# Attention stage: the opening of the tile pipeline on the scalar, vector and tensor engines, with tile 1's scores moved ahead of tile 0's softmax

A Trainium2 kernel in raw Bass, reviewed for correctness before it was run.

## The reference

~~~python
import numpy as np
import jax
import jax.numpy as jnp
def _softmax(x, axis=-1):
    return jax.nn.softmax(x, axis=axis)
def _gelu(x):
    return jax.nn.gelu(x, approximate=True)
def _silu(x):
    return jax.nn.silu(x)
def _sigmoid(x):
    return jax.nn.sigmoid(x)
def _layernorm(x, axis=-1, eps=1e-05):
    m = jnp.mean(x, axis=axis, keepdims=True)
    v = jnp.var(x, axis=axis, keepdims=True)
    return (x - m) / jnp.sqrt(v + eps)
def _scatter_add(tgt, idx, src, axis=0):
    return tgt.at[idx].add(src)
def _segment_sum(src, seg, n):
    return jax.ops.segment_sum(src, seg, n)
kernel_name = 'mk_xattn_ffn_d1_seqx_r2_2a6144'
def setup_inputs(seed: int=0):
    np.random.seed(seed)
    _w = jnp.asarray
    def _rec_inputs():
        import jax
        import jax.numpy as jnp
        _rk = jax.random.key(seed)
        x = 0.0002417 + 0.9998 * jax.random.normal(jax.random.fold_in(_rk, 1), (1, 4096, 512), jnp.float32)
        _lenS = 4096 - jax.random.randint(jax.random.fold_in(_rk, 7), (1,), 0, max(1, 4096 // 4) + 1, jnp.int32)
        _lenS2 = 3202 - jax.random.randint(jax.random.fold_in(_rk, 8), (1,), 0, max(1, 3202 // 4) + 1, jnp.int32)
        _ctx_1024P = jax.random.normal(jax.random.fold_in(_rk, 11), (1, 16, 512), jnp.float32)
        _ctx_1024c = jax.random.dirichlet(jax.random.fold_in(_rk, 511), 0.3 * jnp.ones((16,), jnp.float32), (1, 3202))
        _ctx_1024t = jnp.einsum('bsk,bkd->bsd', _ctx_1024c, _ctx_1024P)
        _ctx_1024t = _ctx_1024t * jax.lax.rsqrt(jnp.mean(jnp.square(_ctx_1024t)) + 1e-12) * 0.953939
        ctx_1024 = 7.22013e-05 + 1.00017 * (_ctx_1024t + 0.3 * jax.random.normal(jax.random.fold_in(_rk, 611), (1, 3202, 512), jnp.float32))
        return (x, ctx_1024)
    x, ctx_1024 = _rec_inputs()
    def _L0_xattn_setup():
        import jax, jax.numpy as jnp
        import numpy as np
        D_MODEL = 512
        B, S = (4, 1024)
        key = jax.random.key(seed)
        ks = jax.random.split(key, 10)
        s = 1.0 / np.sqrt(D_MODEL)
        return {'k': jax.random.normal(ks[0], (B, S, D_MODEL), jnp.float32), 'v': jax.random.normal(ks[1], (B, S, D_MODEL), jnp.float32), 'q': jax.random.normal(ks[2], (B, S, D_MODEL), jnp.float32), 'Wk': jax.random.normal(ks[3], (D_MODEL, D_MODEL), jnp.float32) * s, 'Wv': jax.random.normal(ks[4], (D_MODEL, D_MODEL), jnp.float32) * s, 'bv': jnp.zeros((D_MODEL,), jnp.float32), 'Wq': jax.random.normal(ks[5], (D_MODEL, D_MODEL), jnp.float32) * s, 'bq': jnp.zeros((D_MODEL,), jnp.float32), 'Wo': jax.random.normal(ks[6], (D_MODEL, D_MODEL), jnp.float32) * s, 'bo': jnp.zeros((D_MODEL,), jnp.float32)}
    _L0_xattn_all = _L0_xattn_setup()
    _L0_xattn_in = {k: v for k, v in _L0_xattn_all.items() if k in ('Wk', 'Wv', 'bv', 'Wq', 'bq', 'Wo', 'bo')}
    del _L0_xattn_all
    def _L0_ffn_setup():
        import jax, jax.numpy as jnp
        import numpy as np
        E = 16
        K = 2
        LOAD = 1.0
        def _dispatch(xb, pb, cap):
            T, C = xb.shape
            top_k_probs, ei = jax.lax.top_k(pb, K)
            flat = ei.swapaxes(0, 1).ravel()
            one_hot = jax.nn.one_hot(flat, E, dtype=jnp.int32)
            pos = jnp.cumsum(one_hot, axis=0) * one_hot
            pos = pos.reshape(K, T, E).swapaxes(0, 1)
            pos = jnp.max(pos, axis=-1) - 1
            ei2 = flat.reshape(K, T).swapaxes(0, 1)
            xr = jnp.repeat(xb, K, axis=0)
            buf = jnp.zeros((E, cap, C), xb.dtype)
            buf = buf.at[ei2.ravel(), pos.ravel()].set(xr, mode='drop')
            return (top_k_probs, pos, ei2, buf)
        def _collect(eo_b, ei_b, pos_b, tk_b):
            out = eo_b[ei_b, pos_b]
            return jnp.sum(tk_b[..., None] * out, axis=1)
        key = jax.random.key(seed)
        k1, k2, k3, k4, k5 = jax.random.split(key, 5)
        B, T, C, H = (8, 2048, 512, 256)
        n_layer = 12
        x = jax.random.normal(k1, (B, T, C), dtype=jnp.float32)
        w_router = jax.random.normal(k2, (C, E), dtype=jnp.float32) * 0.02
        w_fc = jax.random.normal(k3, (E, C, H), dtype=jnp.float32) * 0.02
        w_gate = jax.random.normal(k4, (E, C, H), dtype=jnp.float32) * 0.02
        w_proj = jax.random.normal(k5, (E, H, C), dtype=jnp.float32) * (0.02 * (2 * n_layer) ** (-0.5))
        return {'x': x, 'w_router': w_router, 'w_fc': w_fc, 'w_gate': w_gate, 'w_proj': w_proj}
    _L0_ffn_all = _L0_ffn_setup()
    _L0_ffn_in = {k: v for k, v in _L0_ffn_all.items() if k in ('w_router', 'w_fc', 'w_gate', 'w_proj')}
    del _L0_ffn_all
    return {'x': x, 'ctx_1024': ctx_1024, 'L0_xattn_Wk': _L0_xattn_in['Wk'], 'L0_xattn_Wv': _L0_xattn_in['Wv'], 'L0_xattn_bv': _L0_xattn_in['bv'], 'L0_xattn_Wq': _L0_xattn_in['Wq'], 'L0_xattn_bq': _L0_xattn_in['bq'], 'L0_xattn_Wo': _L0_xattn_in['Wo'], 'L0_xattn_bo': _L0_xattn_in['bo'], 'L0_ffn_w_router': _L0_ffn_in['w_router'], 'L0_ffn_w_fc': _L0_ffn_in['w_fc'], 'L0_ffn_w_gate': _L0_ffn_in['w_gate'], 'L0_ffn_w_proj': _L0_ffn_in['w_proj']}
def reference(x, ctx_1024, L0_xattn_Wk, L0_xattn_Wv, L0_xattn_bv, L0_xattn_Wq, L0_xattn_bq, L0_xattn_Wo, L0_xattn_bo, L0_ffn_w_router, L0_ffn_w_fc, L0_ffn_w_gate, L0_ffn_w_proj):
    import jax
    import jax.numpy as jnp
    def _L0_xattn_ref(k, v, q, Wk, Wv, bv, Wq, bq, Wo, bo):
        import jax, jax.numpy as jnp
        import numpy as np
        D_MODEL = 512
        B, S = (4, 1024)
        kp = jnp.einsum('bsd,ed->bse', k, Wk)
        vp = jnp.einsum('bsd,ed->bse', v, Wv) + bv
        qp = jnp.einsum('bsd,ed->bse', q, Wq) + bq
        scale = 1.0 / jnp.sqrt(jnp.float32(kp.shape[-1]))
        scores = jnp.einsum('bqd,bkd->bqk', qp, kp) * scale
        probs = jax.nn.softmax(scores, axis=-1)
        ctx = jnp.einsum('bqk,bkd->bqd', probs, vp)
        return jnp.einsum('bqd,ed->bqe', ctx, Wo) + bo
    def _L0_ffn_ref(x, w_router, w_fc, w_gate, w_proj):
        import jax, jax.numpy as jnp
        import numpy as np
        E = 16
        K = 2
        LOAD = 1.0
        def _dispatch(xb, pb, cap):
            T, C = xb.shape
            top_k_probs, ei = jax.lax.top_k(pb, K)
            flat = ei.swapaxes(0, 1).ravel()
            one_hot = jax.nn.one_hot(flat, E, dtype=jnp.int32)
            pos = jnp.cumsum(one_hot, axis=0) * one_hot
            pos = pos.reshape(K, T, E).swapaxes(0, 1)
            pos = jnp.max(pos, axis=-1) - 1
            ei2 = flat.reshape(K, T).swapaxes(0, 1)
            xr = jnp.repeat(xb, K, axis=0)
            buf = jnp.zeros((E, cap, C), xb.dtype)
            buf = buf.at[ei2.ravel(), pos.ravel()].set(xr, mode='drop')
            return (top_k_probs, pos, ei2, buf)
        def _collect(eo_b, ei_b, pos_b, tk_b):
            out = eo_b[ei_b, pos_b]
            return jnp.sum(tk_b[..., None] * out, axis=1)
        B, T, C = x.shape
        cap = int(LOAD * K * max(1, T / E))
        g = jnp.einsum('btc,ce->bte', x, w_router)
        gate_probs = jax.nn.softmax(g, axis=-1)
        top_k_probs, positions, indices, expert_inputs = jax.vmap(lambda xb, pb: _dispatch(xb, pb, cap))(x, gate_probs)
        expert_inputs = jnp.swapaxes(expert_inputs, 0, 1).reshape(E, B * cap, C)
        gg = jnp.einsum('enc,ech->enh', expert_inputs, w_gate)
        h = jnp.einsum('enc,ech->enh', expert_inputs, w_fc)
        h = jax.nn.silu(gg) * h
        o = jnp.einsum('enh,ehc->enc', h, w_proj)
        expert_outputs = jnp.swapaxes(o.reshape(E, B, cap, C), 0, 1)
        y = jax.vmap(_collect)(expert_outputs, indices, positions, top_k_probs)
        return y
    x = x + _L0_xattn_ref(ctx_1024, ctx_1024, _layernorm(x, axis=-1), L0_xattn_Wk, L0_xattn_Wv, L0_xattn_bv, L0_xattn_Wq, L0_xattn_bq, L0_xattn_Wo, L0_xattn_bo)
    x = x + _L0_ffn_ref(_layernorm(x, axis=-1), L0_ffn_w_router, L0_ffn_w_fc, L0_ffn_w_gate, L0_ffn_w_proj)
    return x
_drawn_inputs = setup_inputs
def setup_inputs(seed=0):
    import zlib
    import numpy as np
    out = dict(_drawn_inputs(seed))
    spreads = {'L0_xattn_bv': (0.0, 0.1), 'L0_xattn_bq': (0.0, 0.362), 'L0_xattn_bo': (0.0, 0.1)}
    factors = {'L0_ffn_w_router': 8.0, 'L0_ffn_w_fc': 8.0, 'L0_ffn_w_gate': 8.0, 'L0_ffn_w_proj': 8.0}
    for name, (base, spread) in spreads.items():
        noise = np.random.default_rng([zlib.crc32(name.encode()), seed]).standard_normal(out[name].shape)
        drawn = base * np.exp(spread * noise) if base else spread * noise
        out[name] = jnp.asarray(drawn.astype(out[name].dtype))
    for name, factor in factors.items():
        out[name] = (out[name] * factor).astype(out[name].dtype)
    return out
~~~

## The kernel before

This version passed the check below.

Parts that the change does not touch are left out, as marked.

~~~python
from contextlib import ExitStack
import concourse.bass as bass
from concourse import mybir
ALU = mybir.AluOpType
ACT = mybir.ActivationFunctionType
AX_X = mybir.AxisListType.X
F32, F16, BF16, I32 = mybir.dt.float32, mybir.dt.float16, mybir.dt.bfloat16, mybir.dt.int32
P = 128
EPS = 1e-5
XN_S = 2.0 ** 10
W_S = 2.0 ** 10
CTX_S = 2.0 ** 7
PR_LN = 15
H_S = 2.0 ** 4
OV_S = 2.0 ** 10
LAST_S = 2.0 ** 2
LN2 = 0.6931471805599453
def three_passes(pe, out, stationary, moving, first, last):
    s_hi, s_lo = stationary
    m_hi, m_lo = moving
    pe.matmul(out, s_hi, m_hi, start=first, stop=False)
    pe.matmul(out, s_hi, m_lo, start=False, stop=False)
    return pe.matmul(out, s_lo, m_hi, start=False, stop=last)
def build(nc, x, ctx_in, Wk, Wv, bv, Wq, bq, Wo, bo, w_router, w_fc, w_gate, w_proj, out):
    _, T, D = x.shape
    S = ctx_in.shape[1]
    E, _, H = w_fc.shape
    KT = D // P
    NT = T // P
    G4 = 4
    NK = S // P
    TAIL = S - NK * P
    CAP = 2 * T // E
    SM = float(D) ** -0.5
    assert D == 512 and 0 < TAIL <= 2 and CAP == 512 and NK % G4 == 1 and H == 2 * P
    x_t = x.rearrange("a (n p) d -> (a n) p d", p=P)
    ctx2 = ctx_in.rearrange("a s d -> (a s) d")
    out_t = out.rearrange("a (n p) d -> (a n) p d", p=P)
    Y_PAD = T
    Y_LAST = T + CAP
    y_dram = nc.dram_tensor("y_dram", [T + CAP + E, D], F32, kind="Internal").ap()
    rows_dram = nc.dram_tensor("rows_dram", [T, 2 * D], F16, kind="Internal").ap()
    blocks_q = nc.dram_tensor("blocks_q", [P, 2 * D], F16, kind="Internal").ap()
    blocks_r = nc.dram_tensor("blocks_r", [P, 2 * D], F16, kind="Internal").ap()
    TW = 8
    tbl_dram = nc.dram_tensor("tbl_dram", [2 * E * CAP, TW], F32, kind="Internal").ap()
    with ExitStack() as whole:
        def sem(name):
            return whole.enter_context(nc.semaphore(name))
        def sb(name, shape, dt, ctx=whole):
            return ctx.enter_context(nc.sbuf_tensor(name, shape, dt))
# ... lines 52 to 56 left out
        PP = sb("PP", [P, NT, 2], F32)
# ... lines 58 to 67 left out
        with ExitStack() as attn:
            S_PAD = -(-S // 16) * 16
# ... lines 70 to 82 left out
def setup(nc, v):
# ... lines 84 to 91 left out
    NC = NK // G4
    assert NK == G4 * NC + 1
    with ExitStack() as c:
# ... lines 95 to 117 left out
        rstd = sb("rstd", [P, 1], F32, c)
        shift = sb("shift", [P, 1], F32, c)
        n_zero = 2 * E * CAP // 2
        zrow = raw_g[:, :, P:2 * P]
# ... lines 122 to 125 left out
        NB = 6
        bank = [c.enter_context(nc.psum_tensor(f"bank{i}", [P, 512], F32)) for i in range(NB)]
        turn = [c.enter_context(nc.psum_tensor(f"turn{i}", [P, 2 * D], F16)) for i in range(2)]
# ... lines 129 to 162 left out
        with nc.Block() as block:
# ... lines 164 to 212 left out
            def _(act):
# ... lines 214 to 217 left out
                def ctx_high(n):
# ... lines 219 to 221 left out
                    act.activation(c16[:, n % 2, 0:D], c_raw[:, n % G4, :], ACT.Copy, scale=CTX_S).then_inc(c_hi, 1)
                def query_high(t):
                    if t:
                        act.wait_ge(t_pe, job["x", 0] + 1)
                    act.wait_ge(xs_ready, t + 1)
                    act.activation(q16[:, 0:D], xqs[:], ACT.Copy, scale=XN_S).then_inc(x_hi, 1)
                def item_high(n, kind, j, cols=512):
                    i = at[n, kind, j]
                    act.wait_ge(i_pe, i + 1)
                    out = kT[:, j, 512 * n:512 * n + cols] if kind == "k" else vv[:, G4 * n + j, 0, :]
                    act.activation(out, item_bank(i)[:, 0:cols], ACT.Copy, scale=1.0 / W_S).then_inc(i_hi, 1)
                def turned(kind, n):
# ... lines 234 to 265 left out
                for n in range(NC):
                    late = None
                    for k in range(G4):
# ... lines 269 to 271 left out
                        if late is not None:
                            turned("c", late)
                        late = G4 * (n + 1) + k if G4 * (n + 1) + k < NK else None
                        if k == 2 and n in x_after:
                            query_high(x_after[n])
                    item_high(n, "v", 0)
                    if late is not None:
                        turned("c", late)
                    for j in range(1, G4):
                        item_high(n, "v", j)
                        if j == 2 and n in x_after:
                            turned("x", x_after[n])
                for k in range(KT):
# ... lines 285 to 289 left out
            def _(dve):
# ... lines 291 to 294 left out
                def item_low(n, kind, j, cols=512):
                    i = at[n, kind, j]
                    dve.wait_ge(i_hi, i + 1)
                    high, low = (kT[:, h * KT + j, 512 * n:512 * n + cols] if kind == "k" else vv[:, G4 * n + j, h, :]
                                 for h in range(2))
                    dve.scalar_tensor_tensor(out=low, in0=item_bank(i)[:, 0:cols], scalar=1.0 / W_S, in1=high,
                                             op0=ALU.mult, op1=ALU.subtract).then_inc(i_lo, 1)
                def turned(kind, n):
# ... lines 303 to 334 left out
                dve.scalar_tensor_tensor(out=cT_tail[:, KT:2 * KT, :],
                                         in0=bank[3][:, 0:KT * TAIL].rearrange("p (t c) -> p t c", c=TAIL),
                                         scalar=CTX_S, in1=cT_tail[:, 0:KT, :],
                                         op0=ALU.mult, op1=ALU.subtract).then_inc(tl_lo, 1)
                def query(t, k):
                    if k == 0:
                        dve.wait_ge(s_x, 16 * (t + 1))
# ... lines 342 to 346 left out
                    if k == 1:
                        dve.wait_ge(rstd_ready, t + 1)
                        dve.tensor_scalar(shift[:], mv[:, 0:1], rstd[:], 1.0, ALU.mult, ALU.subtract)
                        dve.drain()
                        dve.tensor_scalar(xqs[:], xq[:], rstd[:], shift[:], ALU.mult, ALU.subtract).then_inc(xs_ready, 1)
                    if k == 3:
                        dve.wait_ge(x_hi, t + 1)
# ... lines 354 to 369 left out
                for n in range(NC):
                    late = None
                    for k in range(G4):
# ... lines 373 to 375 left out
                        if late is not None:
                            turned("c", late)
                        late = G4 * (n + 1) + k if G4 * (n + 1) + k < NK else None
                        if n in x_after:
                            query(x_after[n], k)
                    item_low(n, "v", 0)
                    if late is not None:
                        turned("c", late)
                    for j in range(1, G4):
                        item_low(n, "v", j)
                        if j == 2 and n in x_after:
                            turned("x", x_after[n])
                for k in range(KT):
# ... lines 389 to 391 left out
            def _(pe):
# ... lines 393 to 398 left out
                def keys(n, k, cols=512):
                    i = at[n, "k", k]
                    own_bank(i)
                    for t in range(KT):
                        if n == 0 and k == 0:
                            pe.wait_ge(w_lo, KT + t + 1)
                        last = three_passes(pe, item_bank(i)[:, 0:cols],
# ... lines 406 to 416 left out
                def turns(kind, n):
                    i = job[kind, n]
                    if kind == "c":
                        pe.wait_ge(c_lo, n + 1)
                    else:
                        pe.wait_ge(x_lo, n + 1)
                    wait_for(pe, (t_act, t_dve)[i % 2], i // 2)
                    rows = c16[:, n % 2] if kind == "c" else q16[:]
                    for q in range(2 * KT):
                        last = pe.transpose(turn[i % 2][:, q * P:(q + 1) * P], rows[:, q * P:(q + 1) * P], ident16[:])
# ... lines 427 to 481 left out
                for n in range(NC):
# ... lines 483 to 487 left out
                    for j in range(G4):
                        values(n, j)
                        if j == 1 and n in x_after:
                            turns("x", x_after[n])
                group_in(NC)
# ... lines 493 to 499 left out
def attend(nc, v):
# ... lines 501 to 504 left out
    D, S, KT, NT, NK, TAIL, E, CAP, SM = (v[n] for n in ("D", "S", "KT", "NT", "NK", "TAIL", "E", "CAP", "SM"))
# ... lines 506 to 511 left out
    CH = 4
    NCH = -(-NK // CH)
    chunk = [(CH * c, min(CH * (c + 1), NK)) for c in range(NCH)]
    groups = ((0, 2 * CH), (2 * CH, 4 * CH), (4 * CH, NK))
    NG = len(groups)
    SKIP = float(1 << 20)
    BL = 32
    NB = P // BL
# ... lines 520 to 522 left out
    with ExitStack() as c_:
# ... lines 524 to 583 left out
        sc = [c_.enter_context(nc.psum_tensor(f"sc{i}", [P, 512], F32)) for i in range(3)]
        acc = c_.enter_context(nc.psum_tensor("acc", [P, 512], F32))
        ps_m = c_.enter_context(nc.psum_tensor("ps_m", [P, 512], F32))
        ps_x = c_.enter_context(nc.psum_tensor("ps_x", [P, 512], F32))
        ps_y = c_.enter_context(nc.psum_tensor("ps_y", [P, 512], F32))
# ... lines 589 to 626 left out
        with nc.Block() as block:
            @block.sync
            def _(sp):
# ... lines 630 to 660 left out
                sp.dma_start(raw_p[:], w_proj[0].rearrange("(k p) d -> p k d", p=P)).then_inc(wp_in, 16)
                def step(t, post, more_x, more_q, turn_q):
                    if more_x:
                        sp.wait_ge(xb_rdy, t + 1)
                        load_x(t + 1)
                    if post:
                        store_x1(t - 1)
                        store_rows(t - 1)
                        store_row_blocks(t - 1)
                    if more_q:
                        load_xq(t + 3)
                    if post:
                        load_row_blocks(t - 1)
                    if turn_q:
                        turn_query(t + 2)
                step(0, False, True, True, True)
                step(1, True, True, True, True)
                with sp.Fori(2, NT - 3) as t:
                    step(t, True, True, True, True)
                step(NT - 3, True, True, False, True)
                step(NT - 2, True, True, False, False)
                step(NT - 1, True, False, False, False)
                store_x1(NT - 1)
                store_rows(NT - 1)
# ... lines 685 to 691 left out
            def _(pool):
# ... lines 693 to 716 left out
                def scatter(t):
# ... lines 718 to 725 left out
                    for k in range(2):
                        pool.indirect_dma_start(tbl_dram, bass.IndirectOffsetOnAxis(ap=idx[:, k:k + 1], axis=0),
                                                tok[:, k, :], None, bounds_check=2 * E * CAP - 1,
                                                oob_is_err=False).then_inc(scat, 16)
                def deviation_q(t):
                    pool.wait_ge(q_var, t - 1)
                    pool.tensor_tensor(rstd_q[:], var_q[:], nhalf[:], ALU.pow).then_inc(q_rstd, 1)
                def sums(t, h):
                    for c in range(1, NCH):
                        a, b = chunk[c]
                        pool.wait_ge(ex_rdy, NG * t + group_of(a) + 1)
                        before_it = s_T[h][:, 0:CH, :] if c == 1 else sum4[:, 0:b - a, :]
                        pool.tensor_tensor(sum4[:, 0:b - a, :], before_it, s_T[h][:, a:b, :], ALU.add)
                        pool.drain()
# ... lines 740 to 742 left out
                    pool.tensor_tensor(sum1[:], sum4[:, 0, :], sum4[:, 1, :], ALU.add).then_inc(sum_rdy, 1)
                def step(t, h, post, more, more_q):
                    if post:
                        deviation(t - 1)
                        add_bias(t)
                    if more_q:
                        deviation_q(t + 2)
                    if more:
                        sums(t + 1, 1 - h)
                    if post:
                        scatter(t - 1)
                add_bias(0)
                sums(0, 0)
                step(0, 0, False, True, True)
                step(1, 1, True, True, True)
                with pool.Fori(1, NT // 2 - 1) as m:
                    for h in range(2):
                        step(2 * m + h, h, True, True, True)
                step(NT - 2, 0, True, True, False)
                step(NT - 1, 1, True, False, False)
                deviation(NT - 1)
                scatter(NT - 1)
                pool.wait_ge(scat, 32 * NT)
            @block.scalar
            def _(act):
                def copied(t, h, c):
                    a, b = chunk[c]
                    act.wait_ge(sc_pe, NCH * t + c + 1)
                    if not isinstance(t, int) or t > 1:
                        act.wait_ge(p_lo, NG * (t - 2) + group_of(a) + 1)
                        act.wait_ge(sum_rdy, t - 1)
                    act.activation(s_T[h][:, a:b, :].rearrange("p k c -> p (k c)"), sc[c % 3][:, 0:(b - a) * P],
                                   ACT.Copy).then_inc(sc_cp, 1)
                def tail_exp(t):
                    act.wait_ge(st_rdy, t + 1)
                    wait_for(act, rinv_rdy, t)
                    act.activation(p_tail[:], s_tail[:], ACT.Exp, bias=e_bias[:], scale=SM / (XN_S * CTX_S)).then_inc(pt_rdy, 1)
                def exponentials(t, h, g):
                    a, b = groups[g]
                    act.wait_ge(sub_rdy, NG * t + g + 1)
                    act.activation(s_T[h][:, a:b, :], s_T[h][:, a:b, :], ACT.Exp, bias=e_bias[:],
                                   scale=SM / (XN_S * CTX_S)).then_inc(ex_rdy, 1)
                def high(t, h, g):
                    a, b = groups[g]
                    act.wait_ge(ex_rdy, NG * t + g + 1)
                    if not isinstance(t, int) or t > 0:
                        act.wait_ge(pv_part, NG * (t - 1) + g + 1)
                    act.activation(pT[:, 0, a:b, :], s_T[h][:, a:b, :], ACT.Copy).then_inc(p_hi, 1)
                def rows_high(t):
                    act.wait_ge(xs_rdy, t + 1)
                    wait_for(act, r_out, 16 * t)
                    wait_for(act, rb_rdy, t)
                    act.activation(row16[:, 0:D], xs2[:], ACT.Copy, scale=XN_S).then_inc(xs_hi, 1)
                def router_sum(t):
                    act.wait_ge(oh_rdy, t + 1)
                    act.activation(rex[:], lg[:], ACT.Exp, bias=negm[:],
                                   accum_out=s_exp[:])
                    act.activation(e_two[:], m12[:, 1:2], ACT.Exp, bias=negm[:]).then_inc(rx_done, 1)
                def query_high(t):
                    act.wait_ge(q_xs, t - 1)
                    wait_for(act, qb_rdy, t - 2)
                    act.activation(q16[:, 0:D], xqs[:], ACT.Copy, scale=XN_S).then_inc(q_hi, 1)
                def step(t, h, post, more, more_q):
                    for c in range(NCH if more else 0):
                        copied(t + 1, 1 - h, c)
                        if c == 2 and post:
                            rows_high(t - 1)
                        if c == 4 and more_q:
                            query_high(t + 2)
                    if post and not more:
                        rows_high(t - 1)
                    if more:
                        tail_exp(t + 1)
                        exponentials(t + 1, 1 - h, 0)
                        exponentials(t + 1, 1 - h, 1)
                        high(t + 1, 1 - h, 0)
                    if more:
                        exponentials(t + 1, 1 - h, 2)
                        high(t + 1, 1 - h, 1)
                    if post:
                        router_sum(t - 1)
                    if more:
                        high(t + 1, 1 - h, 2)
                act.wait_ge(a_wr, 16)
                act.activation(w_r16[:, :, 0, :], w_r[:], ACT.Copy, scale=W_S).then_inc(wr_hi, 1)
                act.wait_ge(a_const, 13)
                for c in range(NCH):
                    copied(0, 0, c)
                tail_exp(0)
                for g in range(NG):
                    exponentials(0, 0, g)
                    high(0, 0, g)
                step(0, 0, False, True, True)
                step(1, 1, True, True, True)
                with act.Fori(1, NT // 2 - 1) as m:
                    for h in range(2):
                        step(2 * m + h, h, True, True, True)
                step(NT - 2, 0, True, True, False)
                step(NT - 1, 1, True, False, False)
                rows_high(NT - 1)
                router_sum(NT - 1)
                act.wait_ge(rx_done, NT)
            @block.vector
            def _(dve):
                def maximum(t, h, c):
                    a, b = chunk[c]
                    if c:
                        dve.drain()
                        dve.wait_ge(sc_cp, NCH * t + c + 1)
                        so_far = s_T[h][:, 0:CH, :] if c == 1 else rm[:, 0:b - a, :]
                        dve.tensor_tensor(rm[:, 0:b - a, :], so_far, s_T[h][:, a:b, :], ALU.max)
                def shift(t, h, more_q):
                    dve.drain()
                    dve.tensor_tensor(rm[:, 0:2, :], rm[:, 0:2, :], rm[:, 2:4, :], ALU.max)
                    dve.drain()
                    dve.tensor_tensor(rm1[:], rm[:, 0, :], rm[:, 1, :], ALU.max).then_inc(rm_rdy, 1)
                    dve.wait_ge(mx_pe, t + 1)
                    dve.reduce_max(mx[:], ps_x[:, 0:P + TAIL], AX_X)
                    dve.drain()
                    dve.tensor_scalar(diag[:], ident[:], mx[:], None, ALU.mult).then_inc(dg_rdy, 1)
                    wait_for(dve, pt_rdy, t)
                    dve.tensor_scalar(s_tail[:], ps_x[:, P:P + TAIL], mx[:], None, ALU.subtract).then_inc(st_rdy, 1)
                    if more_q:
                        query_blocks(t + 1)
                    dve.wait_ge(mb_pe, t + 1)
                    dve.tensor_copy(m_b[:], ps_y[:, 0:P]).then_inc(mb_rdy, 1)
                    dve.drain()
                    for g, (a, b) in enumerate(groups):
                        dve.tensor_tensor(s_T[h][:, a:b, :], s_T[h][:, a:b, :], m_b[:].unsqueeze(1).to_broadcast([P, b - a, P]),
                                          ALU.subtract).then_inc(sub_rdy, 1)
                def low(t, h, g):
                    a, b = groups[g]
                    dve.wait_ge(p_hi, NG * t + g + 1)
                    dve.tensor_tensor(pT[:, 1, a:b, :], s_T[h][:, a:b, :], pT[:, 0, a:b, :], ALU.subtract).then_inc(p_lo, 1)
                def inverse(t):
                    dve.wait_ge(pt_rdy, t + 1)
                    dve.tensor_tensor(rs_v[:], p_tail[:, 0:1], p_tail[:, 1:2], ALU.add)
# ... lines 880 to 887 left out
                def residual(t):
                    dve.wait_ge(pv_part, NG * (t + 1))
                    dve.wait_ge(xb_rdy, t + 1)
                    wait_for(dve, x1_out, 16 * t)
                    for i in range(TAIL):
                        dve.scalar_tensor_tensor(out=x1[:], in0=v_tail[:, i, :], scalar=p_held[:, i:i + 1],
                                                 in1=x1[:] if i else acc[:], op0=ALU.mult, op1=ALU.add)
                        dve.drain()
                    dve.scalar_tensor_tensor(out=x1[:], in0=x1[:], scalar=rinv[:], in1=xb[:],
# ... lines 897 to 939 left out
                def place(t):
# ... lines 941 to 959 left out
                    dve.tensor_tensor(ia[:], ia[:], ib[:], ALU.add).then_inc(idx_rdy, 1)
                def query(t, c):
                    if c == 3:
                        dve.wait_ge(q_ld, 16 * (t - 1))
# ... lines 964 to 972 left out
                        dve.tensor_scalar(xqs[:], xq[:], rstd_q[:], shift_q[:], ALU.mult, ALU.subtract).then_inc(q_xs, 1)
                    if c == 5:
                        dve.wait_ge(q_hi, t - 1)
                        dve.scalar_tensor_tensor(out=q16[:, D:2 * D], in0=xqs[:], scalar=XN_S, in1=q16[:, 0:D],
                                                 op0=ALU.mult, op1=ALU.subtract).then_inc(q_lo, 1)
                def step(t, h, post, more, more_q):
                    if post:
                        residual(t - 1)
                    for c in range(NCH if more else 0):
                        maximum(t + 1, 1 - h, c)
                        if c == 2 and post:
                            normed(t - 1)
                            rows_low(t - 1)
                        if c == 3 and post:
                            row_blocks(t - 1)
                        if more_q:
                            query(t + 2, c)
                    if not more:
                        normed(t - 1)
                        rows_low(t - 1)
                        dve.drain()
                        row_blocks(t - 1)
                    inverse(t)
                    if more:
                        shift(t + 1, 1 - h, more_q)
                    if post:
                        route(t - 1)
                    if more:
                        low(t + 1, 1 - h, 0)
                        low(t + 1, 1 - h, 1)
                    if post:
                        place(t - 1)
                    if more:
                        low(t + 1, 1 - h, 2)
                dve.wait_ge(wr_hi, 1)
                dve.scalar_tensor_tensor(out=w_r16[:, :, 1, :], in0=w_r[:], scalar=W_S, in1=w_r16[:, :, 0, :],
                                         op0=ALU.mult, op1=ALU.subtract).then_inc(wr_lo, 1)
                dve.wait_ge(a_const, 13)
                for c in range(NCH):
                    maximum(0, 0, c)
                shift(0, 0, False)
                for g in range(NG):
                    low(0, 0, g)
                step(0, 0, False, True, True)
                step(1, 1, True, True, True)
                with dve.Fori(1, NT // 2 - 1) as m:
                    for h in range(2):
                        step(2 * m + h, h, True, True, True)
                step(NT - 2, 0, True, True, False)
                step(NT - 1, 1, True, False, False)
                residual(NT - 1)
                normed(NT - 1)
                rows_low(NT - 1)
                dve.drain()
                row_blocks(NT - 1)
                route(NT - 1)
                place(NT - 1)
                dve.wait_ge(tot_pe, 1)
                dve.tensor_copy(tot1[:], ps_y[:, 0:E])
            @block.tensor
            def _(pe):
                def query_of(t):
                    return xrT if isinstance(t, int) and t == 1 else qt
                def scores(t, c):
                    a, b = chunk[c]
                    q_t = query_of(t)
                    if c == 0 and (not isinstance(t, int) or t > 1):
                        pe.wait_ge(q_in, 16 * NB * (t - 1))
                    wait_for(pe, sc_cp, NCH * t + c - 2)
                    for n in range(a, b):
                        for k in range(KT):
                            keys_high, keys_low = (kT[:, h * KT + k, n * P:(n + 1) * P] for h in range(2))
                            last = three_passes(pe, sc[c % 3][:, (n - a) * P:(n - a + 1) * P], (keys_high, keys_low),
                                                (q_t[:, k, :], q_t[:, KT + k, :]), k == 0, k == KT - 1)
                    last.then_inc(sc_pe, 1)
                def tail_scores(t):
                    q_t = query_of(t)
                    wait_for(pe, st_rdy, t)
                    for k in range(KT):
                        three_passes(pe, ps_x[:, P:P + TAIL], (q_t[:, k, :], q_t[:, KT + k, :]),
                                     (kT[:, k, NK * P:S], kT[:, KT + k, NK * P:S]), k == 0, k == KT - 1)
                def greatest(t):
                    pe.wait_ge(rm_rdy, t + 1)
                    pe.transpose(ps_x[:, 0:P], rm1[:], ident[:]).then_inc(mx_pe, 1)
                def spread(t):
                    pe.wait_ge(dg_rdy, t + 1)
                    wait_for(pe, rinv_rdy, t)
                    pe.matmul(ps_y[:, 0:P], ones_f[:], diag[:], start=True, stop=True).then_inc(mb_pe, 1)
                def row_sum(t):
                    pe.wait_ge(sum_rdy, t + 1)
                    pe.wait_ge(mb_rdy, t + 1)
                    pe.matmul(ps_y[:, P:P + 1], sum1[:], ones_f[:, 0:1], start=True, stop=True).then_inc(rs_pe, 1)
                def times_values(t, post, more):
                    wait_for(pe, x1_rdy, t)
                    ends = [b - 1 for a, b in groups]
                    for k in range(NK):
                        for g, (a, b) in enumerate(groups):
                            if k == a:
                                pe.wait_ge(p_lo, NG * t + g + 1)
                        last = three_passes(pe, acc[:], (pT[:, 0, k, :], pT[:, 1, k, :]),
                                            (vv[:, k, 0, :], vv[:, k, 1, :]), k == 0, k == NK - 1)
                        if k in ends:
                            last.then_inc(pv_part, 1)
                        if k == 0:
                            row_sum(t)
                        if more and k == 3:
                            greatest(t + 1)
                        if more and k == 6:
                            spread(t + 1)
                        if post and k == (12 if more else 18):
                            logits(t - 1)
                        if post and k == (23 if more else NK - 1):
                            places(t - 1)
                def logits(t):
                    pe.wait_ge(r_in, 16 * NB * (t + 1))
                    wait_for(pe, idx_rdy, t)
                    for k in range(KT):
                        pe.matmul(ps_m[:, 0:2 * E], xrT[:, k, :], w_r16[:, k].rearrange("p h e -> p (h e)"),
                                  start=(k == 0), stop=False)
                    for k in range(KT):
                        last = pe.matmul(ps_m[:, 0:E], xrT[:, KT + k, :], w_r16[:, k, 0, :],
                                         start=False, stop=(k == KT - 1))
                    last.then_inc(lg_pe, 1)
                def places(t):
                    pe.wait_ge(oh_rdy, t + 1)
                    pe.matmul(ps_m[:, 0:2 * E], before[:], oh[:].rearrange("p k e -> p (k e)"), start=True, stop=False)
                    pe.matmul(ps_m[:, 0:2 * E], ones_b[:], acc_oh[:].rearrange("p k e -> p (k e)"),
                              start=False, stop=True).then_inc(pos_pe, 1)
                def step(t, post, more):
                    for c in range(NCH if more else 0):
                        scores(t + 1, c)
                    if more:
                        tail_scores(t + 1)
                    times_values(t, post, more)
                pe.wait_ge(a_const, 13)
                for c in range(NCH):
                    scores(0, c)
                tail_scores(0)
                greatest(0)
                spread(0)
                pe.wait_ge(wr_lo, 1)
                step(0, False, True)
                step(1, True, True)
                with pe.Fori(2, NT - 2) as t:
                    step(t, True, True)
                step(NT - 2, True, True)
                step(NT - 1, True, False)
                logits(NT - 1)
                places(NT - 1)
                pe.wait_ge(idx_rdy, NT)
                pe.matmul(ps_y[:, 0:E], ones_b[:], acc_oh[:, 0, :], start=True, stop=True).then_inc(tot_pe, 1)
def experts(nc, v):
    sb, sem = v["sb"], v["sem"]
    w_fc, w_gate, w_proj, out_t = (v[n] for n in ("w_fc", "w_gate", "w_proj", "out_t"))
    y_dram, rows_dram, Y_PAD, Y_LAST = (v[n] for n in ("y_dram", "rows_dram", "Y_PAD", "Y_LAST"))
    tbl_dram, TW, T, ident, ident16 = v["tbl_dram"], v["TW"], v["T"], v["ident"], v["ident16"]
    D, KT, NT, E, CAP, H = (v[n] for n in ("D", "KT", "NT", "E", "CAP", "H"))
    raw_g, raw_f, raw_p, wg_in, wf_in, wp_in = (v[n] for n in ("raw_g", "raw_f", "raw_p", "wg_in", "wf_in", "wp_in"))
    R12, PP, P12, OH2, tot1 = (v[n] for n in ("R12", "PP", "P12", "OH2", "tot1"))
    J = CAP // P
    HT = H // P
    PER = 2
    Q = 32
    assert E <= Q
    NY = NT // PER
    with ExitStack() as c_:
        def buf(name, shape, dt):
            return sb(name, shape, dt, c_)
        y_sb = buf("y_sb", [P, NT, D], F32)
        last_o = buf("last_o", [3 * Q, D], F32)
        last_h = buf("last_h", [3 * Q, D], F16)
        last_3 = buf("last_3", [3 * Q, D], F16)
        w_ov = buf("w_ov", [P, NT, E], F32)
        w_two = buf("w_two", [P, NT, E], F32)
        w_3 = buf("w_3", [P, NT, 3 * Q], F16)
        wT = buf("wT", [3 * Q, NT, P], F16)
        rev_e = buf("rev_e", [P, E], F32)
        ov = buf("ov", [P, NT, 2], F32)
        t1m = buf("t1m", [P, E], F32)
        tsel = buf("tsel", [P, NT], F32)
        rr = buf("rr", [P, E, J], F32)
        e_row = buf("e_row", [P, E, J], F32)
        cmp = buf("cmp", [P, E, J], F32)
# ... lines 1156 to 1175 left out
        pg = [c_.enter_context(nc.psum_tensor(f"pg{i}", [P, 512], F32)) for i in range(4)]
        po = [c_.enter_context(nc.psum_tensor(f"po{i}", [P, 512], F32)) for i in range(2)]
        tp = [c_.enter_context(nc.psum_tensor(f"tp{i}", [P, 2 * KT * P], F16)) for i in range(2)]
# ... lines 1179 to 1205 left out
        with nc.Block() as block:
            @block.sync
            def _(sp):
# ... lines 1209 to 1231 left out
                with sp.Fori(1, E // 2 - 1) as m:
                    for b in range(2):
                        step(m, b, True, True)
                step(E // 2 - 1, 0, False, True)
                for j in range(J):
                    sp.wait_ge(o_out[j], 16 * E)
# ... lines 1238 to 1243 left out
            def _(pool):
# ... lines 1245 to 1250 left out
                def gather(e):
                    wait_for(pool, tp_pe, J * (e - 1))
                    for j in range(J):
                        pool.indirect_dma_start(rows[:, e % 2, 2 * D * j:2 * D * (j + 1)], None, rows_dram,
                                                bass.IndirectOffsetOnAxis(ap=gidx[:, e, j:j + 1], axis=0),
                                                bounds_check=T - 1, oob_is_err=False).then_inc(g0_in[j] if e == 0 else g_in[e % 2], 16)
                def scatter(e):
                    for j in range(J):
# ... lines 1259 to 1275 left out
            def _(act):
# ... lines 1277 to 1302 left out
                def step(e, b, down, more):
# ... lines 1304 to 1315 left out
                    if down:
                        out_rows(e - 1, 2, 1 - b)
                        out_rows(e - 1, 3, 1 - b)
                step(0, 0, False, True)
                step(1, 1, True, True)
                with act.Fori(1, E // 2 - 1) as m:
# ... lines 1322 to 1347 left out
            def _(dve):
# ... lines 1349 to 1380 left out
                def table(lower, up, out):
                    dve.tensor_copy(up[:], lower[:, E * J:2 * E * J])
                    dve.drain()
                    low = lower[:, 0:E * J].rearrange("p (e j) -> p e j", j=J)
                    dve.tensor_tensor(grow[:], up[:].rearrange("p (e j) -> p e j", j=J), low, ALU.subtract)
                    dve.drain()
                    dve.tensor_tensor(grow[:], cmp[:], grow[:], ALU.mult)
                    dve.drain()
                    dve.tensor_tensor(out[:], grow[:], low, ALU.add)
                table(pg[0], up_t, g_tok)
                dve.drain()
# ... lines 1392 to 1473 left out
            def _(pe):
# ... lines 1475 to 1485 left out
                def rows_T(e, m, j, b):
                    if isinstance(e, int) and e == 0:
                        pe.wait_ge(g0_in[j], 16)
                    elif j == 0:
                        pe.wait_ge(g_in[b], 16 * J * (m + b))
                    if j < 2:
                        wait_for(pe, (xt_act, xt_dve)[j % 2], 2 * e)
                    else:
                        pe.wait_ge((xt_act, xt_dve)[j % 2], 2 * e + 1)
                    for i in range(2 * KT):
# ... lines 1496 to 1536 left out
                for j in range(J):
                    rows_T(0, 0, j, 0)
                step(0, 0, False, True)
                step(0, 1, True, True)
                with pe.Fori(1, E // 2 - 1) as m:
# ... lines 1542 to 1561 left out
_INS = ["x", "ctx_1024", "L0_xattn_Wk", "L0_xattn_Wv", "L0_xattn_bv", "L0_xattn_Wq", "L0_xattn_bq", "L0_xattn_Wo",
        "L0_xattn_bo", "L0_ffn_w_router", "L0_ffn_w_fc", "L0_ffn_w_gate", "L0_ffn_w_proj"]
def kernel(**inputs):
# ... lines 1565 to 1567 left out
    from concourse.bass_utils import run_bass_kernel_spmd as _run
    nc = _bacc.Bacc("TRN2", target_bir_lowering=False, num_devices=1)
    arrays, args = {}, []
    for name in _INS:
        a = _np.ascontiguousarray(inputs[name])
        arrays[f"in_{name}_dram"] = a
        args.append(nc.dram_tensor(f"in_{name}_dram", a.shape, _mybir.dt.from_np(a.dtype), kind="ExternalInput").ap())
    out = nc.dram_tensor("out_0_dram", inputs["x"].shape, _mybir.dt.float32, kind="ExternalOutput").ap()
# ... lines 1576 to 1579 left out
~~~

## The change

The change fills the start of the attention pipeline. The tensor engine computes tile 1's scores straight after tile 0's and slips `greatest(0)` and `spread(0)` between chunks, so it does not idle while the vector engine finds tile 0's maximum. The scalar engine interleaves tile 1's copies out of PSUM with tile 0's exponentials. The vector engine takes tile 1's running maxima and prepares tile 2's query while tile 0's low halves become ready. From `step(1, ...)` on, the schedule is as before.

~~~diff
--- before.py
+++ after.py
@@ -801,10 +801,10 @@
                 def query_high(t):
                     act.wait_ge(q_xs, t - 1)
                     wait_for(act, qb_rdy, t - 2)
                     act.activation(q16[:, 0:D], xqs[:], ACT.Copy, scale=XN_S).then_inc(q_hi, 1)
-                def step(t, h, post, more, more_q):
-                    for c in range(NCH if more else 0):
+                def step(t, h, post, more, more_q, copies=True):
+                    for c in range(NCH if more and copies else 0):
                         copied(t + 1, 1 - h, c)
                         if c == 2 and post:
                             rows_high(t - 1)
                         if c == 4 and more_q:
@@ -827,13 +827,23 @@
                 act.activation(w_r16[:, :, 0, :], w_r[:], ACT.Copy, scale=W_S).then_inc(wr_hi, 1)
                 act.wait_ge(a_const, 13)
                 for c in range(NCH):
                     copied(0, 0, c)
+                for c in range(3):
+                    copied(1, 1, c)
                 tail_exp(0)
-                for g in range(NG):
-                    exponentials(0, 0, g)
-                    high(0, 0, g)
-                step(0, 0, False, True, True)
+                exponentials(0, 0, 0)
+                copied(1, 1, 3)
+                high(0, 0, 0)
+                exponentials(0, 0, 1)
+                copied(1, 1, 4)
+                high(0, 0, 1)
+                exponentials(0, 0, 2)
+                copied(1, 1, 5)
+                high(0, 0, 2)
+                copied(1, 1, 6)
+                query_high(2)
+                step(0, 0, False, True, True, False)
                 step(1, 1, True, True, True)
                 with act.Fori(1, NT // 2 - 1) as m:
                     for h in range(2):
                         step(2 * m + h, h, True, True, True)
@@ -1010,11 +1020,17 @@
                 dve.wait_ge(a_const, 13)
                 for c in range(NCH):
                     maximum(0, 0, c)
                 shift(0, 0, False)
+                for c in range(NCH):
+                    maximum(1, 1, c)
+                    query(2, c)
+                    if c > 3:
+                        low(0, 0, c - 4)
+                inverse(0)
+                shift(1, 1, True)
                 for g in range(NG):
-                    low(0, 0, g)
-                step(0, 0, False, True, True)
+                    low(1, 1, g)
                 step(1, 1, True, True, True)
                 with dve.Fori(1, NT // 2 - 1) as m:
                     for h in range(2):
                         step(2 * m + h, h, True, True, True)
@@ -1107,12 +1123,17 @@
                 pe.wait_ge(a_const, 13)
                 for c in range(NCH):
                     scores(0, c)
                 tail_scores(0)
-                greatest(0)
-                spread(0)
+                for c in range(NCH):
+                    scores(1, c)
+                    if c == 1:
+                        greatest(0)
+                    if c == 2:
+                        spread(0)
+                tail_scores(1)
                 pe.wait_ge(wr_lo, 1)
-                step(0, False, True)
+                times_values(0, False, True)
                 step(1, True, True)
                 with pe.Fori(2, NT - 2) as t:
                     step(t, True, True)
                 step(NT - 2, True, True)
~~~

## The check

The check is the build for the chip, then a run in the instruction-level simulator with its race detector on. The run must end, and the outputs must be finite and agree with the reference within bounds. The ways it can end:

A. it passes
B. a data race: two accesses to the same memory (SBUF, PSUM or DRAM) that nothing orders, a PSUM bank conflict among them
C. a semaphore race: a wait that different increments can meet, or an increment or clear that is not ordered with a wait and can change what the wait sees
D. deadlock or hang: instructions wait on each other for ever, whether the build finds the cycle, the simulator stops, or the run times out
E. NaN or inf turns up in an output or on the way
F. wrong values: finite, but they differ from the reference by more than the check allows
G. a read of memory that was never written or still holds another tile's data, or an access out of bounds
H. the build refuses the kernel: no space, an operand or instruction that the hardware rules do not allow, or a check of the builder such as low-precision accumulation
I. the chip stops the program with an error

## The review, before the run

Sizes: NT = 32, NK = 25, CH = 4, so NCH = 7 (the last chunk is one block wide), and NG = 3.

**Score banks `sc[0..2]`.** PE writes them in `scores`, and ACT reads them in `copied`. Both index with `c % 3`, where c restarts at 0 for each tile. A tile therefore uses banks 0,1,2,0,1,2,0, and chunk 6 of one tile shares bank 0 with chunk 0 of the next. The only guard on reuse is `wait_for(pe, sc_cp, NCH * t + c - 2)`.
- Within a tile it is exact. At t = 0, c = 6 it waits for 4, which is chunk 3 copied.
- At t = 1, c = 1 it waits for 6, while bank 1 was last used by chunk 4 and needs 5. At c = 2 it waits for 7, while bank 2 needs 6. Both are safe.
- At t = 1, c = 0 it waits for 5, meaning chunks 0 to 4 of tile 0 are copied. Bank 0 holds chunk 6, whose copy brings `sc_cp` to 7. The guard is two short.

The old prologue closed this gap indirectly. `greatest(0)` stood before `scores(1, 0)` and waits `rm_rdy >= 1`. The vector engine raises that only after `maximum(0, 0, 6)`, which waits `sc_cp >= 7`. The steady loop is covered in the same way, because `greatest(t + 1)` sits inside `times_values(t)`, ahead of the next tile's scores.

The new prologue issues `scores(1, 0)` and `scores(1, 1)` before `greatest(0)`. Between `scores(0, 6)` and `scores(1, 0)` stands only `tail_scores(0)`, whose `wait_for(pe, st_rdy, 0)` waits for nothing.

So ACT's `copied(0, 0, 6)`, reading `sc[0][:, 0:128]`, and PE's first matmul of `scores(1, 0)`, writing those same columns with `start=True`, have no order. They are also close in time: ACT can start only at `sc_pe >= 7`, and PE has just twelve two-column matmuls before it reaches bank 0. The PSUM page of the Trainium skill says that a TensorE write and a ScalarE access to one bank and quadrant collide rather than arbitrate. This place deserves the least trust.

**Deadlock.**
- PE's `greatest(0)` needs only tile 0's copies. `spread(0)` needs `dg_rdy`, which follows `mx_pe`.
- `scores(1, 6)` needs `sc_cp >= 11`, which is `copied(1, 1, 3)`. ACT reaches it after `exponentials(0, 0, 0)`, which needs `sub_rdy >= 1` and so `spread(0)`, already issued by then.
- DVE's `query(2, 5)` waits `q_hi >= 1`. ACT raises it after `copied(1, 1, 6)` and `high(0, 0, 2)`, and neither needs DVE's later work.
- Pool reaches `deviation_q(2)` after `sums(0, 0)`, which needs `ex_rdy >= 3`. ACT gets there without DVE's `low`.
- `inverse(0)` follows the row sum in `times_values(0)`, which needs `p_lo >= 1` (issued at c = 4) and `sum_rdy >= 1`. No cycle found.

**Counts.** ACT's `copied` order is still tile 0 chunks 0 to 6, then tile 1 chunks 0 to 6, each once, with `copies=False` dropping the repeat. `ex_rdy`, `p_hi` and `p_lo` keep group order. `query_high(2)` and `query(2, c)` occur once each.

**Other buffers.**
- `s_T[1]` is separate from `s_T[0]` and fresh, so tile 1's copies need no release wait.
- `ps_x`: `tail_scores(1)` waits `st_rdy >= 1`, after DVE has read tile 0's maximum and tail. Safe.
- `ps_y`: `row_sum(0)` waits `mb_rdy`, and `spread(1)` waits `rinv_rdy >= 1`. Safe.
- `rm`, `rm1`, `diag`: DVE rewrites `rm1` after its `mx_pe >= 1` wait, and `diag` after `mb_pe >= 1`. Safe.
- `pT`: `high(1, 1, g)` still waits `pv_part`. Safe.
- `xrT` as tile 1's query: its reload with row blocks follows `residual(0)`, hence `pv_part >= 3`, which PE raises after `scores(1)`. Safe as far as shown.

Shapes, dtypes and arithmetic are unchanged. If the copy loses the race, the values would also be wrong, but the race detector should report the unordered pair first.

Chances: A 7%, B 86%, C 1%, D 3%, E 0.5%, F 1.5%, G 0.5%, H 0.3%, I 0.2%.

Forecast: B

## The result

The version failed with a data race.

~~~text
PsumBankConflict: PSUM bank conflict (core 0): Activation READ(sc0) and the earlier PE WRITE(sc0) both use PSUM bank 0, partitions 0-31, and nothing orders them: the earlier instruction is PE instruction #1258 and engine Activation is only synchronized with PE instructions through #1232. Two engines may not access one 2048-byte PSUM bank within the same 32-partition quadrant at the same time, reads included and whether or not their bytes overlap (here partitions 0-127 on PE and 0-127 on Activation): the bank is one single-ported RAM per partition and the hardware does not arbitrate. On trn2 the NEFF runs to completion and NRT reports TRAINIUM_NC_ERROR_TYPE_PSUM_COLLISION (NRT_EXEC_COMPLETED_WITH_ERR, code 1004), a colliding read can return corrupted data and a colliding Activation or DVE write is mostly dropped; measured for every pairing of a PE write, an Activation read or write and a DVE read or write in one block, clean across quadrants and across banks. Order the two with a semaphore wait, or put them on different banks. (neuron-cc's scheduler fences such pairs, in a pass concourse does not run; Tile serializes the accesses to each PSUM bank.)
Prior Instruction I-3784 :  PE Matmult out=[dt.float32@sc0_set+128:[[512, 128], [1, 128]]] in=[dt.float16@xrT_set+512:[[1024, 128], [1, 128]], dt.float16@kT_set+128:[[25728, 128], [1, 128]]] start_tensor_calc=False stop_tensor_calc=False tile_size=(128, 128) tile_position=(0, 0) 
Current Instruction I-2239 : ACT Activation wait:S[sc_pe]>=7 out=[dt.float32@s_T0_set+3072:[[3200, 128], [1, 128]]] in=[dt.float32@sc0_set:[[512, 128], [1, 128]], 0, 1, 0] func=ActivationFunctionType.Copy  update:S[sc_cp]++1
~~~

## The repair

A later version passed the same check. Against the failing version:

~~~diff
--- before.py
+++ after.py
@@ -1118,18 +1118,19 @@
                     for c in range(NCH if more else 0):
                         scores(t + 1, c)
                     if more:
                         tail_scores(t + 1)
                     times_values(t, post, more)
                 pe.wait_ge(a_const, 13)
                 for c in range(NCH):
                     scores(0, c)
                 tail_scores(0)
+                pe.wait_ge(sc_cp, NCH)
                 for c in range(NCH):
                     scores(1, c)
                     if c == 1:
                         greatest(0)
                     if c == 2:
                         spread(0)
                 tail_scores(1)
                 pe.wait_ge(wr_lo, 1)
                 times_values(0, False, True)
~~~

## Why

**The fault.** The new prologue runs `scores(1, 0)` straight after `tail_scores(0)`, and only then `greatest(0)`. `scores` picks its bank with `sc[c % 3]`, and c restarts at 0 for every tile. Tile 0's chunk 6 and tile 1's chunk 0 therefore use the same bank, `sc[0]`, one after the other.

The release wait in `scores` is `wait_for(pe, sc_cp, NCH * t + c - 2)`. It assumes that a bank was last used three chunks earlier. With NCH = 7 that holds inside a tile but not across the tile boundary:

- t = 1, c = 0 waits for 5, but bank 0 was last filled by chunk 6 and needs `sc_cp` at 7.
- t = 1, c = 1 waits for 6, and bank 1 was last filled by chunk 4 and needs 5.
- t = 1, c = 2 waits for 7, and bank 2 was last filled by chunk 5 and needs 6.

Only c = 0 is short, by two. In the old prologue `greatest(0)` stood before `scores(1, 0)`. Its `pe.wait_ge(rm_rdy, t + 1)` is met only after `maximum(0, 0, 6)`, which waits for `sc_cp` at 7. The move took that ordering away.

**How the message comes about.** The Activation instruction carries `S[sc_pe]>=7`, reads `sc0` from column 0 and writes `s_T0_set+3072`. 3072 is 24 × 128, so this is `copied(0, 0, 6)`, the copy of key block 24.

The PE instruction takes its moving operand at `xrT_set+512` and its weights at `kT_set+128`, and writes `sc0_set+128`. `query_of(1)` is `xrT`, offset 512 is the low half at k = 0, and offset 128 is key block 1. It is the second of the three passes for block 1 of `scores(1, 0)`.

The numbers agree with this. Activation is ordered with PE through #1232. After the last matmul of chunk 6 come 12 tail matmuls, 12 for block 0 of tile 1, and two more for block 1. That is 26, and 1232 + 26 = 1258, provided the printed numbers count no separate wait between them.

The reported pair touches disjoint columns, 128 to 255 against 0 to 127, and conflicts as a bank. By the same count, block 0's twelve writes to columns 0 to 127 come before #1258 in PE's order. They are the columns that the copy reads, and nothing orders them with it either.

**The repair.** The one added line, `pe.wait_ge(sc_cp, NCH)`, stands after `tail_scores(0)` and before the loop over `scores(1, c)`. Only `copied` raises `sc_cp` in the code shown, once per chunk and in order, so 7 means that `copied(0, 0, 6)` has finished with `sc[0]`. This is a cure: PE cannot touch the bank until the reader is done.

It cannot deadlock. `copied(0, 0, 6)` needs `sc_pe` at 7, and PE raises that in `scores(0, 6)`, ahead of the new wait in code order. The tail matmuls still run before the wait.

The repair changes nothing else. The reordered scalar and vector prologues stayed as they were and passed with it. The release formula in `scores` also stayed. From tile 2 on it is still covered by `greatest(t + 1)` inside `times_values(t)`.

**Not settled.** Whether, and how far, the outputs of the failing version would have been off is not run, since the checker stopped first.

## On a chip

It can do harm on a chip: the PSUM page of the Trainium skill reports measured collisions between a TensorE write and a ScalarE read of one bank and quadrant, with wrong data read and the run ending with status 1004. Even without an overlap in time, the code lets PE overwrite columns 0 to 127 before the copy, and tile 0 would then take tile 1's scores of key block 0 for its own key block 24. Whether the two meet in time on a chip is not run.

## The review in hindsight

The review was right, in both the letter and the place. The deciding step was to set the wait value beside the last user of each bank at the tile boundary: "At t = 1, c = 0 it waits for 5, meaning chunks 0 to 4 of tile 0 are copied. Bank 0 holds chunk 6". It then asked what had covered the gap before, and found `greatest(0)` with its wait on `rm_rdy`.

One detail differs from the run. The review named the first matmul of `scores(1, 0)` as the partner, writing the same columns. The tool named a later matmul of the same chunk, on the next 128 columns of the bank. The missing order is the same one. The count of twelve tail matmuls in between fits the printed instruction numbers.

## What to carry to other kernels

When work is moved earlier, list the waits it used to stand behind, including those aimed at other buffers, and check which of them silently guarded the buffers it touches. A ring indexed by a counter that restarts each trip, such as `c % 3` with seven chunks, does not keep its reuse distance across the restart unless the ring length divides the count, so compute the release wait for the first uses of the next trip with real numbers. For PSUM, treat unordered accesses by two engines to one bank and quadrant as a conflict even when their columns differ.
